# A change to a kernel

A Trainium2 kernel in raw Bass. Each change is traced through the code before it is run; then its result is given, and at the end why.

## The kernel

This version passes the check below. Parts that the changes do not touch are left out, as marked.

~~~python
import concourse.bass as bass
from concourse import mybir
from contextlib import ExitStack
F32 = mybir.dt.float32
BF16 = mybir.dt.bfloat16
I32 = mybir.dt.int32
U32 = mybir.dt.uint32
ALU = mybir.AluOpType
ACT = mybir.ActivationFunctionType
AX = mybir.AxisListType
P = 128
B, C, HW, PS = 32, 3, 96, 16
G = HW // PS
ED = 256
# ... lines 15 to 18 left out
S = NP + 1
TOK = B * S
NT = 10
QP = 64
PATCH_TILES = NT - 1
PAIRS = B // 2
# ... lines 25 to 29 left out
H1, DK, DC = 8, 128, 32
E1, FF1, SF = 16, 256, 1024
NU0, NU1 = (TOK + E0 * (UNIT0 - 1)) // UNIT0, (TOK + E1 * (UNIT1 - 1)) // UNIT1
NT0, NT1 = NU0 // UNITS0, NU1 // UNITS1
MOST = [(TOK + unit - 1) // unit for unit in (UNIT0, UNIT1)]
assert NU0 == NT0 * UNITS0 and NU1 == NT1 * UNITS1
BLOCKS = [(0, 512), (512, 512), (1024, TOK - 1024)]
class Chain:
    def __init__(self, engine, sem, per=None, start=0):
        self.engine, self.sem, self.per, self.start, self.base, self.n = engine, sem, per, start, start, 0
    def at(self, i):
        assert self.n in (0, self.per), (self.n, self.per)
        self.base, self.n = i * self.per + self.start, 0
    def did(self, ins):
        ins.then_inc(self.sem, 1)
        self.n += 1
    def wait(self):
        self.engine.wait_ge(self.sem, self.base + self.n)
def pipelined(engine, n, *stages):
    longest = max(delay for _, delay in stages)
    def step(at, r=None):
# ... lines 51 to 57 left out
    for at in range(2 * first):
# ... lines 59 to 62 left out
    for at in range(2 * (n // 2), n + longest):
# ... lines 64 to 66 left out
    for at in range(n + longest):
# ... lines 68 to 71 left out
def vit_tower(nc, a, out):
    ctx = ExitStack()
    with ctx:
        def sb(name, shape, dt=F32):
            return ctx.enter_context(nc.sbuf_tensor(name, shape, dt))[:]
# ... lines 77 to 86 left out
        xn = sb("xn", [P, NT, ED])
        xT = sb("xT", [P, KC, NT * P])
        ident = sb("ident", [P, P])
# ... lines 90 to 95 stand in the diff
        iota_e = sb("iota_e", [P, NU1])
        thresholds = sb("thresholds", [P, sum(MOST)])
        lower_e = sb("lower_e", [P, E1, E1])
# ... lines 99 to 122 left out
        iota_p = sb("iota_p", [P, 1])
# ... lines 124 to 126 left out
        of_tile = sb("of_tile", [P, NT, NT0])
        token_of = sb("token_of", [P, NT, 2, NT0], BF16)
# ... lines 129 to 144 left out
        keyT = sb("keyT", [P, H1 // 2, P])
        valO = sb("valO", [P, 2, ED])
        bias_o = sb("bias_o", [P, ED])
        KB = 256
        R1, R2, R3, RE = 0, 64 * KB, 96 * KB, 156 * KB
        arena = sb("arena", [P, RE])
        arena_ap = arena[:, :]
        class Area:
            def __init__(self, start, end):
                self.next, self.end = start, end
            def take(self, *shape):
                n = 1
                for x in shape:
                    n *= x
                v = arena_ap[:, self.next:self.next + n]
                self.next += n
                assert self.next <= self.end, (self.next, self.end)
                if len(shape) == 1:
                    return v
                names = "abcd"[:len(shape)]
                return v.rearrange(f"p ({' '.join(names)}) -> p {' '.join(names)}",
                                   **{c: s for c, s in zip(names, shape)})
# ... lines 167 to 170 left out
        wx = Area(R2 - 8 * KB, R2)
        qT, kT, vT, woe = (wx.take(KC, ED) for _ in range(4))
        wx = Area(R1 + 52 * KB, R2 - 8 * KB)
        woT = wx.take(KC, ED)
        tiled_v, tiled_o, blockM = (wx.take(P) for _ in range(3))
        prep = Area(R2, R3)
        wq_raw, wk_raw, wv_raw, wo_raw = (prep.take(KC, ED) for _ in range(4))
        late = Area(R3 + 32 * KB, RE)
# ... lines 179 to 192 stand in the diff
        x_a = emb.take(C, PS, HW)
        sparse_v = emb.take(16, P)
# ... lines 195 to 198 left out
        emb1 = Area(R1, R2 - 8 * KB)
# ... lines 200 to 205 left out
        pos_rows, added_rows = xn[:, NT - 2, :], xn[:, NT - 1, :]
        at0 = Area(R3, R3 + 32 * KB)
# ... lines 208 to 212 left out
        at0 = Area(R3 + 32 * KB, RE)
# ... lines 214 to 223 left out
        moe = Area(R3 + 32 * KB, RE)
        experts0 = rings(moe, FF0, FF0 // P)
        at1 = Area(R3, R3 + 32 * KB)
        lat_u = at1.take(B, QP)
        lat_k = at1.take(B * S + QP - S)
        keys = at1.take(H1 // 2, B * S)
        at1 = Area(R2, R3)
        ctx1T = at1.take(2, NT * P)
        lat_v = at1.take(2, 2, 2 * DC)
# ... lines 233 to 236 left out
        sh = Area(RE - 24 * KB, RE)
# ... lines 238 to 240 left out
        sh = Area(R3, RE - 24 * KB)
        sT = sh.take(SF // P, 512)
        sg = sh.take(2, 512)
        scratch1 = sh.next
        experts1 = rings(sh, 2 * FF1, FF1 // P)
        spare_down = sh.take(2, FF1 // P * ED)
        columns = xn.rearrange("p t e -> p (t e)")
# ... lines 248 to 254 left out
        for start, end, E, nu in ((scratch0, RE, E0, NU0), (scratch1, RE - 24 * KB, E1, NU1)):
# ... lines 256 to 317 left out
        loads["attn1b"] = [
            (uv_raw[0:DC, :], a["L1_attn_W_UV"]), (uv_raw[DC:DC + 1, :], row("L1_attn_b_UV")),
            (wo1_raw, rows("L1_attn_W_O")), (b_o[0:1, :], row("L1_attn_b_O"))]
# ... lines 321 to 337 left out
        def arrived(engine, name, n=None):
            engine.wait_ge(load_sem[name], 16 * (len(loads[name]) if n is None else n))
        (prep_zeroed, consts_ready, averages_ready, prep_mm, prep_out, tiled_ready, ln1_stats, ln1_sd,
         ln1_turned, ln1_columns, laid, patch_mm, patchT_ready, z_mm, z_taken, ln2_stats, ln2_sd, rows_added, added_stored, embedded,
         ln_stats, ln_sd, nmr_ready, xn_ready, xT_mm, xT_ready,
         qk_mm, sq_ready, var_mm, log_ready, inverse_ready, late_stats, qk_norm, khead_ready, at0_zeroed,
         v_mm, v_ready, q_ready, k_ready, s_mm, s_taken, p_exp, h_loaded, t_mm, pT_ready, c_mm,
         c_norm, heads_mm, yT_ready, o_mm, o_taken,
# ... lines 346 to 349 left out
         prep_zeroed consts_ready averages_ready prep_mm prep_out tiled_ready ln1_stats ln1_sd
         ln1_turned ln1_columns laid patch_mm patchT_ready z_mm z_taken ln2_stats ln2_sd rows_added added_stored embedded
         ln_stats ln_sd nmr_ready xn_ready xT_mm xT_ready
         qk_mm sq_ready var_mm log_ready inverse_ready late_stats qk_norm khead_ready at0_zeroed
         v_mm v_ready q_ready k_ready s_mm s_taken p_exp h_loaded t_mm pT_ready c_mm
         c_norm heads_mm yT_ready o_mm o_taken
# ... lines 356 to 377 left out
        rows_stored, columns_ready, token_mm, token_at_ready = [sem(n) for n in """
         rows_stored columns_ready token_mm token_at_ready""".split()]
        below_ready = sem("below_ready")
        QK = [(which, (c,), n) for n in range(2) for which in range(2) for c in range(KC)] + [
            (which, (0, 1), 2) for which in range(2)]
        def qk_columns(v):
# ... lines 384 to 390 stand in the diff
        def prep_bank(n):
            if FIRST <= n < REST:
                return 2 + n % 2
            return 7 if n < 0 or n % 2 == 0 else 6 if n < FIRST else 4
# ... lines 395 to 408 left out
        LAID = [PATCHES.index((c, t, 2)) for t in (0, G) for c in range(C)] + [len(PATCHES)]
# ... lines 410 to 416 left out
        def keys_before(pair):
            return 4 if 2 * pair + 1 < 13 else 8 if 2 * pair + 1 < 26 else 12
# ... lines 419 to 431 stand in the diff
                    engine.dma_start(dst, src).then_inc(load_sem[name], 16)
        block = ctx.enter_context(nc.Block())
        @block.sync
        def _(sp):
            load(sp, "proj", slice(0, 1))
            load(sp, "sparse")
            load(sp, "added")
            for c in range(C):
                load(sp, f"x_a{c}", slice(0, 2))
            load(sp, "x_b")
            sp.wait_ge(rows_added, 1)
            sp.dma_start(added, added_rows[0:S, :]).then_inc(added_stored, 16)
            load(sp, "attn0")
            sp.wait_ge(prep_zeroed, 1)
            sp.wait_ge(added_stored, 16)
            load(sp, "pos")
            load(sp, "small")
            zx = sorted_x1.rearrange("(n p) e -> p n e", p=P)
            for n in range(0, NT1, 8):
                m = min(8, NT1 - n)
                sp.dma_start(zx[:, n:n + m, :], zero.rearrange("p (o e) -> p o e", o=1).broadcast_to((P, m, ED)))\
                  .then_inc(zero_stored, 16)
            load(sp, "w2", slice(1, E0 // 2))
# ... lines 455 to 466 left out
            load(sp, "w1", slice(0, E0 // 2))
            sp.wait_ge(qk_norm, len(QK))
            load(sp, "w1", slice(E0 // 2, E0 - 2))
            sp.wait_ge(prep_out, prep_done(FIRST - 1))
            load(sp, "w1", slice(E0 - 2, E0 - 1))
            load(sp, "w2", slice(0, 1))
            def store_context(i):
                sp.wait_ge(c_norm, i + 1)
# ... lines 475 to 486 left out
            for i in range(PAIRS + 1):
                if i == PAIRS - 1:
                    sp.wait_ge(s_mm, PAIRS)
                    load(sp, "attn1a")
                if i < PAIRS:
                    store_context(i)
                if i:
# ... lines 494 to 500 stand in the diff
                def front(i, s, k):
                    sp.wait_ge(rows_mm[1], i)
                    sp.dma_start(rows_in[1][:, s:s + 1, :], xs[:, bass.ds(i, 1), :]).then_inc(rows_loaded[1][s], 16)
                sp.wait_ge(scattered, 16 * NT)
                pipelined(sp, NT1, (front, 0))
            def b2_rows(i, s, k):
                if i == 0:
                    sp.wait_ge(prep_mm, 1 + len(PREP))
                if i >= 2:
                    sp.wait_ge(y_stored[0][s], 16 * k)
                for q in range(UNITS0):
                    u = UNITS0 * i + q
                    e = sp.value_load(tile_e[0:1, 0, u:u + 1], min_val=0, max_val=E0 - 1)
                    sp.dma_start(rows_out[0][UNIT0 * q:UNIT0 * q + UNIT0, s, :],
                                 a["L0_ffn_b2"][bass.ds(e, 1), :].broadcast_to((UNIT0, ED))).then_inc(b2_loaded[s], 16)
# ... lines 516 to 518 left out
            load(sp, "shared_g")
            load(sp, "shared_up")
            for landed in gathered:
                sp.wait_ge(landed, 2 * 16)
            load(sp, "shared_d")
            load(sp, "gate_up", slice(0, GATE_UP_LATE[0]))
            sp.wait_ge(w_mm, 8)
            load(sp, "gate_up", slice(*GATE_UP_LATE))
            sp.wait_ge(w_mm, 12)
            load(sp, "gate_up", slice(GATE_UP_LATE[1], E1))
            sp.wait_ge(o1_mm, NT)
            load(sp, "down")
# ... lines 531 to 539 left out
        def _(pool):
            ch = Chain(pool, sem("pool_chain"))
# ... lines 542 to 544 left out
            def select(v, pattern, op, fill, base, mult):
                ch.did(pool.affine_select(out=v, in_=v, pattern=pattern, compare_op=op, fill=fill, base=base,
                                          channel_multiplier=mult))
# ... lines 548 to 565 left out
            ch.wait()
            pool.sem_inc(consts_ready, 1)
            ch.did(pool.iota(iota_j[:], pattern=[[1, P]], base=P * NT0, channel_multiplier=0,
# ... lines 569 to 574 stand in the diff
                .then_inc(rows_added, 1)
            zeroed(keyT[:], down_u[:], down_k[:], bias_u[:], bias_k[:], zero, h[:, NT - 1, :])
            ch.wait()
            for v, at in ((bias_u, DC), (bias_u, 64 + DC), (bias_k, 2 * DC)):
# ... lines 579 to 581 left out
            pool.sem_inc(prep_zeroed, 1)
# ... lines 583 to 592 left out
            pool.sem_inc(at0_zeroed, 1)
            def queries(i):
                v = qn[:, :, 2 * i:2 * i + 2, :].rearrange("p c j n -> p c (j n)")
                pool.tensor_scalar(v, v, q_w[:, 0:1], q_b[:, 0:1], ALU.mult, ALU.add).then_inc(q_ready, 1)
            def keys_of(i):
                if i >= 2:
                    pool.wait_ge(s_mm, i - 1)
                for c in range(KC):
                    pool.tensor_tensor(
                        out=k_ring[i % 2][:, c],
                        in0=kn[:, c, 2 * i:2 * i + 2, :].rearrange("p j (o n) -> p j o n", o=1)
                        .broadcast_to((P, 2, 4, S)),
                        in1=k_of[:].rearrange("p (o h q) -> p o h q", o=1, q=1).broadcast_to((P, 2, 4, S)),
                        op=ALU.mult).then_inc(k_ready, 1)
            arrived(pool, "small")
# ... lines 608 to 611 left out
            for i in range(PAIRS):
                keys_of(i)
                if i + 2 < PAIRS:
                    queries(i + 2)
            def store_tokens():
                for t in range(NT):
                    n = P if t < NT - 1 else B
                    pool.wait_ge(xn_ready, NT + t + 1)
                    pool.dma_start(rows0[P * t:P * t + n, :], xn[0:n, t, :]).then_inc(rows_stored, 16)
            def tokens_by_place():
                pool.wait_ge(below_ready, 1)
                ch.did(pool.tensor_tensor(out=of_tile[:], in0=below[:, :, 1:NT0 + 1], in1=below[:, :, 0:NT0],
                                          op=ALU.subtract))
                ch.wait()
# ... lines 626 to 633 stand in the diff
                    pool.wait_ge(rows_stored, 16 * NT)
                    pool.wait_ge(prep_mm, 1 + PREP.index("uk1") + 1)
                pool.wait_ge(rows_mm[0], i)
                pool.indirect_dma_start(
                    out=rows_in[0][:, i % 2, :], out_offset=None, in_=rows0,
                    in_offset=bass.IndirectOffsetOnAxis(ap=token_at[:, i:i + 1].bitcast(U32), axis=0))\
                    .then_inc(rows_loaded[0][i % 2], 16)
            def store_rows0(i):
                pool.wait_ge(y_ready[0], i + 1)
                pool.dma_start(sorted_y[0][P * i:P * i + P, :], rows_out[0][:, i % 2, :]).then_inc(y_stored[0][i % 2], 16)
            def scatter1():
                pool.wait_ge(slots_ready, 2)
                pool.wait_ge(zero_stored, 16 * ZEROS)
                for t in range(NT):
                    n = P if t < NT - 1 else B
                    pool.indirect_dma_start(
                        out=sorted_x1, out_offset=bass.IndirectOffsetOnAxis(
                            ap=slot[0:n, 1, t:t + 1].bitcast(U32), axis=0),
                        in_=xn[0:n, t, :], in_offset=None).then_inc(scattered, 16)
# ... lines 653 to 658 left out
            def gather(l):
                for s in range(2):
                    pool.wait_ge(y_stored[l][s], 16 * ((nt_of[l] + 1 - s) // 2))
                for t in range(NT):
                    n = P if t < NT - 1 else B
                    pool.indirect_dma_start(
                        out=xn[0:n, t, :], out_offset=None, in_=sorted_y[l],
                        in_offset=bass.IndirectOffsetOnAxis(ap=slot[0:n, l, t:t + 1].bitcast(U32), axis=0))\
                        .then_inc(gathered[t // 2], 16)
            store_tokens()
            tokens_by_place()
# ... lines 670 to 675 stand in the diff
            def normalise1(i):
                pool.wait_ge(p1_sum, i + 1)
                pv = p1_ring[:, i % 3, :, 0:S]
                pool.tensor_tensor(out=pv, in0=pv, in1=sm1[:, i % 3, :].rearrange("p (g o) -> p g o", o=1)
                                   .broadcast_to((P, 8, S)), op=ALU.mult).then_inc(p1_norm, 1)
            def add_bias(t):
                pool.tensor_tensor(out=h[:, t, :], in0=h[:, t, :], in1=bias_o[:], op=ALU.add).then_inc(bias_added, 1)
            pool.wait_ge(prep_out, prep_done(len(PREP) - 1))
# ... lines 684 to 686 left out
            for i in range(PAIRS):
# ... lines 688 to 694 left out
        def _(act):
            def evacuated(done, dst, src):
                act.activation(dst, src, ACT.Copy).then_inc(done, 1)
            load(act, "ln1")
            load(act, "proj", slice(1, 4))
            for c in range(C):
                load(act, f"x_a{c}", slice(2, 4))
# ... lines 702 to 709 left out
            def prep_out_of_psum(n):
                what = PREP[n]
                if what in ("v", "mix"):
                    return
                act.wait_ge(prep_mm, n + 2)
                src = bank(prep_bank(n))
                two = lambda v: v.rearrange("p k e -> p (k e)")
                if what in ("q", "k", "woT", "woe"):
                    dst = {"q": qT, "k": kT, "woT": woT, "woe": woe}[what]
                    evacuated(prep_out, two(dst), src)
                elif what == "router":
                    evacuated(prep_out, two(routerT1[:]), src[:, 0:KC * E1])
                elif what == "b1":
                    evacuated(prep_out, two(b1T[:]), src[:, 0:E0 * FF0 // P])
                elif what in ("uk0", "uk1"):
                    m = 4 * (what == "uk1")
                    evacuated(prep_out, two(ukT[:, m:m + 4, :]), src[:, 0:4 * (DC + 1)])
                elif what in ("uq", "uv"):
                    evacuated(prep_out, two(uqT if what == "uq" else uvT), src[:, 0:H1 * (DC + 1)])
                elif what == "keyT":
                    evacuated(prep_out, keyT[0:65].rearrange("p a (r n) -> p (a r) n", r=2)[:, :, 0:DC + 1],
                              src[0:65, 0:H1 * (DC + 1)].rearrange("p (g n) -> p g n", g=H1))
                elif what == "valO":
                    evacuated(prep_out, two(valO[:]), src)
                elif what == "bias_o":
                    evacuated(prep_out, bias_o[:], src[:, 0:ED])
            def lay(j):
                if j < C:
                    arrived(act, f"x_a{j}")
# ... lines 739 to 772 left out
            def xT_out(n, t):
                act.wait_ge(xT_mm, NT * n + t + 1)
# ... lines 775 to 782 left out
            act.wait_ge(prep_mm, 1)
# ... lines 784 to 832 left out
            for v in range(len(QK)):
# ... lines 834 to 838 left out
                if v == len(QK) - 2:
                    prep_out_of_psum(PREP.index("b1"))
            prep_out_of_psum(PREP.index("woT"))
            scale_keys(len(QK) - 2)
            scale_keys(len(QK) - 1)
            prep_out_of_psum(PREP.index("woe"))
            act.wait_ge(at0_zeroed, 1)
            def values(i):
# ... lines 847 to 849 left out
                for half in range(2):
                    r = slice(64 * half, 64 * half + S)
# ... lines 852 to 870 left out
            for at in range(PAIRS + DRAIN):
                if 1 <= at <= PAIRS:
# ... lines 873 to 875 left out
                if at < PAIRS:
# ... lines 877 to 883 left out
                if at == PAIRS:
# ... lines 885 to 888 left out
                if at == PAIRS + DRAIN - 2:
                    for t in range(4, 7):
                        xT_out(1, t)
                for n in PREP_AT.get(at, ()):
                    prep_out_of_psum(n)
            deviation(1, 2)
            for t in range(7, NT):
# ... lines 896 to 902 stand in the diff
            expert = {}
            def experts_of_bias(i, s, k):
                expert[i] = [act.value_load(tile_e[0:1, 0, u:u + 1], min_val=0, max_val=E0 - 1)
                             for u in range(UNITS0 * i, UNITS0 * i + UNITS0)]
            def xfront(i, s, k):
                act.wait_ge(rows_mm[0], i + 2)
# ... lines 909 to 914 stand in the diff
                for c in range(FF0 // P):
                    for q, e in enumerate(expert[i]):
# ... lines 917 to 983 left out
            def values1(i):
                act.wait_ge(lv_mm, i + 1)
                for half in range(2):
                    r = slice(64 * half, 64 * half + 64)
                    act.activation(lat_v[r, i % 2, :, DC * half:DC * half + DC],
                                   bank(6)[r, 0:2 * DC].rearrange("p (j d) -> p j d", j=2), ACT.Copy).then_inc(lv_ready, 1)
# ... lines 990 to 1061 left out
        def _(dve):
# ... lines 1063 to 1067 left out
            dve.sem_inc(hid_ready[1], 1)
# ... lines 1069 to 1099 left out
            dve.wait_ge(consts_ready, 1)
# ... lines 1101 to 1112 left out
            dve.scalar_tensor_tensor(out=wg_proj, in0=over(bank(5)[:, 0:ED], PC), scalar=-1.0 / PD, in1=wg_proj,
                                     op0=ALU.mult, op1=ALU.add).then_inc(averages_ready, 1)
# ... lines 1115 to 1118 left out
            def take_z(t):
                dve.wait_ge(z_mm, t + 1)
                if t == 0:
                    dve.wait_ge(ln1_sd, 1)
                    dve.wait_ge(prep_out, 1)
                if t == G:
                    dve.wait_ge(ln1_sd, 2)
                dve.scalar_tensor_tensor(out=xn[:, t, :], in0=bank(2 + t % G)[:, 0:ED], scalar=rstd[:, t:t + 1],
                                         in1=bias_z, op0=ALU.mult, op1=ALU.add).then_inc(z_taken, 1)
# ... lines 1128 to 1142 left out
            def embed(b):
# ... lines 1144 to 1153 left out
                if t1 == NT:
                    dve.sem_inc(embedded, 1)
# ... lines 1156 to 1161 left out
            def normalise(n, t0, t1):
                for t in range(t0, t1):
                    dve.tensor_scalar(xn[:, t, :], h[:, t, :], meanvar[:, t, 0:1], rstd[:, t:t + 1],
                                      ALU.subtract, ALU.mult).then_inc(xn_ready, 1)
# ... lines 1166 to 1175 left out
            def negate0(b):
# ... lines 1177 to 1179 left out
                dve.scalar_tensor_tensor(out=nmr[:, t0:t1], in0=meanvar[:, t0:t1, 0], scalar=-1.0, in1=rstd[:, t0:t1],
                                         op0=ALU.mult, op1=ALU.mult).then_inc(nmr_ready, 1)
            def take(t):
                take_z(t)
                z_stats(t)
# ... lines 1185 to 1232 left out
            def value_weights():
                dve.wait_ge(prep_mm, 1 + PREP.index("v") + 1)
# ... lines 1235 to 1241 left out
            def mixing():
                dve.wait_ge(prep_mm, 1 + MIX + 1)
                dve.scalar_tensor_tensor(out=blockM, in0=bank(7 - MIX % 2)[:, 0:P], scalar=1.0 / (P * P),
                                         in1=blk, op0=ALU.mult, op1=ALU.mult).then_inc(mixed, 1)
# ... lines 1246 to 1260 left out
            def soften(i):
# ... lines 1262 to 1267 left out
                dve.tensor_tensor(out=p_ring[:, i % 2, :, 0:S].rearrange("p (s g) n -> p s g n", s=2), in0=sc,
                                  in1=mx[:, i % 2, :].rearrange("p (s g o) -> p s g o", s=2, o=1)
                                  .broadcast_to((P, 2, 8, S)), op=ALU.subtract).then_inc(s_taken, 1)
            def contexts_out(i):
# ... lines 1272 to 1277 left out
                dve.tensor_tensor(out=ctx_ring[:, i % 2, :].rearrange("p (g d) -> p g d", d=HD0),
                                  in0=both[:, :, 0:HD0], in1=wide(sm[:, i % 2, :], HD0), op=ALU.mult).then_inc(c_norm, 1)
# ... lines 1280 to 1303 left out
            def route_top(l):
# ... lines 1305 to 1311 left out
                if l:
                    dve.sem_inc(top_ready, 1)
# ... lines 1314 to 1327 left out
                dve.sem_inc(onehot_ready, 1)
# ... lines 1329 to 1354 left out
            def columns_of_tokens():
                dve.scalar_tensor_tensor(out=below[:], in0=over(iota_e[:, 0:NT0 + 1], NT), scalar=float(P),
                                         in1=wide(slot_f[:], NT0 + 1), op0=ALU.mult, op1=ALU.is_gt).then_inc(below_ready, 1)
# ... lines 1358 to 1363 left out
                dve.tensor_tensor(out=at_column, in0=over(iota_j[:], NT), in1=wide(column[:], P), op=ALU.is_equal)\
                   .then_inc(columns_ready, 1)
            def tokens_at():
                dve.wait_ge(token_mm, 1)
                ch.did(dve.tensor_reduce(token_f[:], bank(6)[:, 0:2 * NT0].rearrange("p (c i) -> p i c", c=2), axis=AX.X,
                                         op=ALU.add))
                ch.wait()
                dve.tensor_copy(token_at[:], token_f[:]).then_inc(token_at_ready, 1)
            def route_units(l):
                E, nu = e_of[l], nu_of[l]
                tl, bs, en = tiles_e[:, 0:E], base_e[:, 0:E], end_e[:, 0:E]
                ch.did(dve.tensor_tensor(out=en, in0=bs, in1=tl, op=ALU.add))
# ... lines 1376 to 1379 left out
                ch.did(dve.tensor_reduce(tile_e_f[0:1, 0:nu], tile_cmp[l], axis=AX.X, op=ALU.add))
# ... lines 1381 to 1384 left out
                dve.sem_inc(slots_ready, 1)
            route_top(0)
            dve.wait_ge(gate_ready, 1)
            ch.did(dve.tensor_reduce(weight[:], logits[:, :, 0:E0], axis=AX.X, op=ALU.add))
# ... lines 1389 to 1396 left out
            def add_gated(src, t):
                return dve.scalar_tensor_tensor(out=h[:, t, :], in0=src, scalar=weight[:, t:t + 1],
                                                in1=h[:, t, :], op0=ALU.mult, op1=ALU.add)
            expert = {}
            def spare_of(l):
# ... lines 1402 to 1405 left out
                def body(i, s, k):
                    if i == 0:
                        arrived(dve, ("w1", "gate_up")[l])
                        dve.wait_ge((rows_stored, scattered)[l], 16 * NT)
# ... lines 1410 to 1418 left out
            def spare_w2(i):
                if i == 0:
                    arrived(dve, "w2")
# ... lines 1422 to 1425 left out
                n = FF0 // P * ED
                dve.tensor_copy(spare_out[0][i == NT0 - 1][0], w2[:, bass.ds(expert[i] * n, n)])\
                   .then_inc(spare_out_ready[0], 1)
            def take_hid0(i, s, k):
                dve.wait_ge(hidT_mm[0], i)
                for half in range(2):
                    dve.wait_ge(hid_mm[0], i * 2 + half + 1)
                    dve.tensor_copy(hid[0][:, s, 512 * half:512 * half + 512], bank(2 + half)).then_inc(hid_ready[0], 1)
            def take_y0(i, s, k):
                dve.wait_ge(y_mm[0], i + 2)
                dve.wait_ge(b2_loaded[s], 16 * UNITS0 * (k + 1))
                dve.tensor_tensor(out=rows_out[0][:, s, :], in0=rows_out[0][:, s, :], in1=bank(6)[:, 0:ED], op=ALU.add)\
# ... lines 1438 to 1445 left out
            for at in range(NT0 + 2):
# ... lines 1447 to 1451 left out
                    spares0(at, at % 2, at // 2)
                if at == NT0:
# ... lines 1454 to 1459 stand in the diff
            dve.sem_inc(at1_zeroed, 1)
            def add_experts(t0, t1):
                for t in range(t0, t1):
                    dve.wait_ge(gathered[t // 2], 2 * 16)
                    ch.did(add_gated(xn[:, t, :], t))
# ... lines 1465 to 1484 left out
            def sums1(i):
                dve.wait_ge(p1_exp, i + 1)
                ch.did(dve.tensor_reduce(sm1[:, i % 3, :], p1_ring[:, i % 3, :, 0:S], axis=AX.X, op=ALU.add))
                ch.wait()
                dve.reciprocal(sm1[:, i % 3, :], sm1[:, i % 3, :]).then_inc(p1_sum, 1)
            def add_heads1(t):
# ... lines 1491 to 1493 left out
                dve.tensor_tensor(out=h[0:m, t, :], in0=h[0:m, t, :], in1=bank(5)[0:m, 0:ED], op=ALU.add)\
                   .then_inc(o_taken, 1)
            for at in range(PAIRS + HEADS1 + 1):
                if 1 <= at <= PAIRS:
                    sums1(at - 1)
                if at < PAIRS:
# ... lines 1500 to 1509 left out
            def shared_part(v):
# ... lines 1511 to 1514 left out
                dve.tensor_tensor(out=sT[:, f, 0:n], in0=bank(up_bank(v))[:, 0:n], in1=sg[:, v % 2, 0:n],
                                  op=ALU.mult).then_inc(sT_ready, 1)
# ... lines 1517 to 1521 left out
            def shared_out(bl):
                c0, n = BLOCKS[bl]
                for t in range(c0 // P, (c0 + n + P - 1) // P):
                    m = min(P, TOK - t * P)
                    dve.wait_ge(sho_mm, t + 1)
                    dve.tensor_tensor(out=h[0:m, t, :], in0=h[0:m, t, :], in1=bank(4 + t % 4)[0:m, 0:ED], op=ALU.add)\
                       .then_inc(sho_taken, 1)
            for v in range(SF // P):
# ... lines 1530 to 1534 left out
                if v == 3:
                    dve.wait_ge(gate_ready, 2)
                    dve.wait_ge(xT_mm, 4 * NT)
                    for t in range(NT):
                        ch.did(dve.tensor_scalar(xn[:, t, :], xn[:, t, :], weight[:, t:t + 1], None, ALU.mult))
# ... lines 1540 to 1546 left out
            def take_hid1(i, s, k):
                dve.wait_ge(hidT_mm[1], i)
                dve.wait_ge(silu1, i + 1)
                dve.tensor_tensor(out=hid[1][:, s, FF1:2 * FF1], in0=bank(2 + s)[:, FF1:2 * FF1], in1=hid[1][:, s, 0:FF1],
                                  op=ALU.mult).then_inc(hid_ready[1], 1)
# ... lines 1552 to 1554 left out
            for t in range(NT):
                m = P if t < NT - 1 else B
                dve.wait_ge(gathered[t // 2], 4 * 16)
                dve.tensor_tensor(out=h[0:m, t, :], in0=h[0:m, t, :], in1=xn[0:m, t, :], op=ALU.add)\
# ... lines 1559 to 1564 left out
        def _(pe):
            def product(dst, terms):
                for n, (l, r) in enumerate(terms):
                    last = pe.matmul(dst, l, r, start=n == 0, stop=n == len(terms) - 1)
                return last
            for ahead in (*rows_mm, *hidT_mm, *y_mm):
                pe.sem_inc(ahead, 1)
            pe.wait_ge(consts_ready, 2)
            def turned(dst, src, ident_n=P):
                return pe.transpose(dst, src, ident[0:ident_n, 0:ident_n])
            def prep_step(n):
                what = PREP[n]
                if n == 0:
                    arrived(pe, "attn0")
                    pe.wait_ge(prep_zeroed, 1)
                    pe.wait_ge(averages_ready, 1)
                    pe.wait_ge(prep_out, 1)
                elif what == "uk0":
                    arrived(pe, "attn1a")
# ... lines 1584 to 1589 stand in the diff
                    u = 5 if what == "v" else 4
                    pe.wait_ge(qk_norm, u + 1)
                if n >= 2:
                    if n - 2 == MIX:
                        pe.wait_ge(mixed, 2)
                    if n - 2 == PREP.index("v"):
                        pe.wait_ge(mixed, 1)
                    pe.wait_ge(prep_out, prep_done(n - 2))
# ... lines 1598 to 1614 left out
                elif what in ("uk0", "uk1"):
                    for m in range(4):
                        hd = m + 4 * (what == "uk1")
                        last = turned(b[:, (DC + 1) * m:(DC + 1) * (m + 1)], uk_raw[0:DC + 1, DK * hd:DK * hd + DK],
                                      DC + 1)
                elif what in ("uq", "uv"):
                    w = uq_raw if what == "uq" else uv_raw
                    for hd in range(H1):
                        last = turned(b[:, (DC + 1) * hd:(DC + 1) * (hd + 1)], w[0:DC + 1, DK * hd:DK * hd + DK],
                                      DC + 1)
                elif what == "keyT":
                    pe.wait_ge(prep_out, prep_done(n - 1))
                    for hd in range(H1):
                        o = (DC + 1) * hd
                        pe.matmul(b[0:DC, o:o + DC + 1], ukT[:, hd, 0:DC], uqT[:, hd, :], start=True, stop=True)
                        pe.matmul(b[DC:2 * DC, o:o + DC + 1], qr_raw[0:DC + 1, hd, :], ident[0:DC + 1, 0:DC + 1],
                                  start=True, stop=True)
                        last = pe.matmul(b[64:65, o:o + DC + 1], ukT[:, hd, DC:DC + 1], uqT[:, hd, :],
                                         start=True, stop=True)
                elif what == "valO":
                    pe.wait_ge(prep_out, prep_done(n - 1))
                    for hd in range(H1):
                        r, half = 32 * (hd // 2), hd % 2
# ... lines 1638 to 1645 stand in the diff
                elif what == "woe":
                    pe.wait_ge(mixed, 2)
                    for m in range(KC):
                        last = pe.matmul(b[:, ED * m:ED * m + ED], blockM, woT[:, m, :], start=True, stop=True)
                last.then_inc(prep_mm, 1)
            def patches_in(u):
# ... lines 1652 to 1654 left out
                if u in LAID:
                    pe.wait_ge(laid, LAID.index(u) + 1)
                ring = patch[:, LAID_BY[u] % 2]
                for q in range(2 * m):
                    dst = bank(u % 2)[:, P * q:P * q + P]
                    chunk = slice(P * (q % 2), P * (q % 2) + P)
# ... lines 1661 to 1671 left out
            def turn_normed(n, t):
# ... lines 1673 to 1675 left out
                for k in range(KC):
                    last = turned(bank((2 if n >= 2 else 0) + t % 2)[:, P * k:P * k + P], xn[:, t, P * k:P * k + P])
                last.then_inc(xT_mm, 1)
            arrived(pe, "ln1")
# ... lines 1680 to 1683 left out
            arrived(pe, "proj")
            product(bank(5)[:, 0:ED], [(ln1_cols[:, f // 2, f % 2:f % 2 + 1].broadcast_to((P, P)), w_proj[:, f, :])
# ... lines 1686 to 1690 left out
            product(bank(7)[:, 0:ED], [(ln1_cols[:, f // 2, 2 + f % 2:3 + f % 2].broadcast_to((P, P)), w_proj[:, f, :])
                                       for f in range(PC)] + [(ones_row[0:1, :], b_proj[0:1, :])]).then_inc(prep_mm, 1)
            pe.wait_ge(averages_ready, 2)
            pe.wait_ge(prep_out, 1)
# ... lines 1695 to 1743 left out
            pe.wait_ge(prep_out, prep_done(EARLY - 1))
# ... lines 1745 to 1769 left out
            def scores0(i):
                pe.wait_ge(q_ready, min(i + 2, PAIRS))
# ... lines 1772 to 1790 left out
            def context0(i):
                pe.wait_ge(pT_ready, i + 1)
                pe.wait_ge(v_ready, 2 * i + 2)
                if i:
                    pe.wait_ge(c_norm, i)
# ... lines 1796 to 1826 left out
            pe.wait_ge(prep_out, prep_done(FIRST - 1))
            for at in range(PAIRS + DRAIN):
                if at == 0:
                    values0(0)
                if at < PAIRS:
                    scores0(at)
                if 1 <= at <= PAIRS:
# ... lines 1834 to 1836 left out
                if 1 <= at < PAIRS:
                    values0(at)
                if 1 <= at <= PAIRS:
# ... lines 1840 to 1843 left out
                if at == PAIRS:
                    pe.wait_ge(s_taken, PAIRS)
                    turn_and_route(0)
                if at == PAIRS + DRAIN - 2:
                    turn_and_route(1)
                for n in PREP_AT.get(at, ()):
                    prep_step(n)
            turn_and_route(2)
            pe.wait_ge(xT_ready, 2 * NT)
            def turn_shared_weights(v0, v1):
                for v in range(v0, v1):
                    arrived(pe, ("shared_g", "shared_up", "shared_d")[v // 4])
# ... lines 1856 to 1878 left out
            def tokens_by_place():
                pe.wait_ge(columns_ready, 3)
                for t in range(NT):
                    n = P if t < NT - 1 else B
                    last = pe.matmul(bank(6)[:, 0:2 * NT0], at_column[0:n, t, :],
                                     token_of[0:n, t].rearrange("p c i -> p (c i)"), start=t == 0, stop=t == NT - 1)
# ... lines 1885 to 1894 stand in the diff
            expert = [{}, {}]
            def expert_of(l):
                def body(i, s, k):
                    expert[l][i] = pe.value_load(tile_e[0:1, l, P // unit_of[l] * i:P // unit_of[l] * i + 1], min_val=0, max_val=e_of[l] - 1)
                return body
            def by_units(dst, lefts, weights, e, per, step, spares):
                unit = P // (1 + len(spares))
                for c, left in enumerate(lefts):
                    rights = [weights[:, bass.ds(e * per + step * c, dst.shape[1])]] + [
                        v[:, step * c:step * c + dst.shape[1]] for v in spares]
                    for q, right in enumerate(rights):
                        r = slice(unit * q, unit * q + unit)
# ... lines 1907 to 1937 left out
            for at in range(NT0 + 2):
# ... lines 1939 to 1945 left out
                    hidden0(at - 1, (at - 1) % 2, (at - 1) // 2)
                if at == NT0:
# ... lines 1948 to 1953 stand in the diff
                pe.wait_ge(xT_ready, 2 * NT + LATENT_TILES[bl][1])
                if v == 2:
                    pe.wait_ge(lat_ready, 2)
                product(bank(LATENT_BANK[v])[:, 0:n], [((down_u, down_k)[which][:, k, :], xT[:, k, c0:c0 + n])
                                                       for k in range(KC)]).then_inc(lat_mm, 1)
            def keys1(v):
# ... lines 1960 to 1963 left out
                pe.matmul(bank(KEY_BANK[v])[:, 0:n], keyT[:, v % 4, :], lat_k[:, c0:c0 + n], start=True, stop=True)\
# ... lines 1965 to 1990 left out
            def scores1(i):
# ... lines 1992 to 1994 left out
                for j in range(2):
                    for half in range(2):
                        r = slice(64 * half, 64 * half + 64)
# ... lines 1998 to 2001 left out
            def values1(i):
                if i:
                    pe.wait_ge(lv_ready, 2 * i)
                for j in range(2):
                    at = S * (2 * i + j)
                    for half in range(2):
                        last = pe.matmul(bank(6)[64 * half:64 * half + 64, DC * j:DC * j + DC], lat_k[0:DC, at:at + QP],
                                         ident[0:DC, 0:DC], start=True, stop=True)
# ... lines 2010 to 2137 left out
~~~

## The check

Each version is built for the chip and then run in the instruction-level simulator with its race detector on. The run must end, and the outputs must be finite and agree with the reference within bounds. A version can fail by a data race, a semaphore race, a deadlock, NaN or inf, wrong values, a read of memory that it has not written, or a refusal by the build. The simulator fills memory that was never written with NaN and refuses most reads of bytes that still belong to an earlier tile. The race detector takes semaphore waits and drains, with what follows from them, as order. Queue order serves between TensorE's matmuls and transposes, except in the row-tile case below; on another engine it does not order a compute instruction's write after an earlier compute instruction's read, whatever the distance. It also counts as data races, when nothing orders them, two engines on one PSUM bank and 32-partition quadrant, reads included; two matmuls from different row tiles of one tiling mode into one bank and quadrant; and two Pool instructions in which different Q7 cores both read or both write the same 16 partitions, the cores being counted from each operand's start partition. A wait on an engine's compute instruction covers its earlier compute instructions. Most reads of SBUF or PSUM bytes last written under another tensor's name are refused, padding included.

## Change 1, to the kernel above

~~~diff
--- before.py
+++ after.py
@@ -90,6 +90,7 @@
         block16 = sb("block16", [P, 8, 16])
         centre = sb("centre", [P, P])
         average = sb("average", [P, P])
+        ones_col = sb("ones_col", [P, 1])
         ones_row = sb("ones_row", [1, P])
         before = sb("before", [P, P], BF16)
         ones16 = sb("ones16", [P, P], BF16)
@@ -179,14 +180,15 @@
         uk_raw, uq_raw = (late.take(H1 * DK) for _ in range(2))
         qr_raw = late.take(H1, DC)
         uv_raw = late.take(H1 * DK)
-        wo1_raw = late.take(H1, ED)
+        assert late.next <= R3 + 54 * KB
+        late.next = R3 + 54 * KB
         uvT = late.take(H1, DC + 1)
-        b_o = late.take(ED)
         assert late.next <= R3 + 56 * KB
         late.next = R3 + 56 * KB
         ukT = late.take(H1, DC + 1)
         uqT = late.take(H1, DC + 1)
         scratch0 = late.next
+        wo1_raw, b_o, o_part = xn[:, 0:H1, :], xn[:, H1, :], xn[:, H1 + 1, :]
         squares = Area(R1 + 32 * KB, R2 - 8 * KB)
         sq = squares.take(10, 512)
         emb = Area(R3, RE)
@@ -384,7 +386,7 @@
             return len(QK[v][1]) * BLOCKS[QK[v][2]][1]
         SCALE0, SCALE1 = HD0 ** -0.5, (DK + DC) ** -0.5
         PREP = ["q", "k", "v", "b1", "woT", "mix", "woe", "uk0", "uk1", "uq", "router", "keyT", "uv", "valO", "bias_o"]
-        EARLY, FIRST, REST = PREP.index("v"), PREP.index("uk0"), PREP.index("uv")
+        EARLY, FIRST, REST = PREP.index("v"), PREP.index("uk0"), PREP.index("keyT")
         MIX = PREP.index("mix")
         def prep_done(n):
             return 1 + n + 1 - (n >= MIX) - (n >= PREP.index("v"))
@@ -419,13 +421,13 @@
         def turned_at(t1):
             return max(LAST_PAIR[t1 - 1] + HEADS1 + 2, len(FILL))
         LATENTS = [(which, bl) for bl in range(len(BLOCKS)) for which in range(2)]
+        CONSTS = 2
         e_of = [E0, E1]
         nt_of = [NT0, NT1]
         nu_of = [NU0, NU1]
         unit_of = [UNIT0, UNIT1]
         ZEROS = (NT1 + 7) // 8
-        PREP_AT = {PAIRS + 1: range(FIRST, FIRST + 2), PAIRS + 2: range(FIRST + 2, FIRST + 4),
-                   PAIRS + 3: range(FIRST + 4, REST)}
+        PREP_AT = {PAIRS + 1: range(FIRST, FIRST + 2), PAIRS + 2: range(FIRST + 2, REST)}
         def load(engine, name, part=slice(None)):
             with nc.allow_non_contiguous_dma(reason="columns of a few vectors"):
                 for dst, src in loads[name][part]:
@@ -494,7 +496,10 @@
                     load_heads(i - 1)
             load(sp, "w2", slice(E0 // 2, E0))
             sp.wait_ge(o_mm, NT)
-            load(sp, "attn1b")
+            load(sp, "attn1b", slice(0, 2))
+            sp.wait_ge(xT_mm, 2 * NT)
+            sp.wait_ge(rows_stored, 16 * NT)
+            load(sp, "attn1b", slice(2, 4))
             load(sp, "w1", slice(E0 - 1, E0))
             def experts1_rows():
                 xs = sorted_x1.rearrange("(t p) e -> p t e", p=P)
@@ -569,6 +574,7 @@
                              allow_small_or_imprecise_dtypes=True))
             ch.did(pool.iota(iota_p[:], pattern=[[0, 1]], base=0, channel_multiplier=1,
                              allow_small_or_imprecise_dtypes=True))
+            ch.did(pool.memset(ones_col[:], 1.0))
             pool.memset(ones_row[:], 1.0).then_inc(consts_ready, 1)
             arrived(pool, "added")
             pool.tensor_tensor(out=added_rows[0:S, :], in0=added_rows[0:S, :], in1=pos_rows[0:S, :], op=ALU.add)\
@@ -626,8 +632,20 @@
                 pool.tensor_tensor(out=token_of[:, :, 0, :], in0=of_tile[:],
                                    in1=thresholds[:, 0:UNITS0 * NT:UNITS0].rearrange("p (t o) -> p t o", o=1).broadcast_to((P, NT, NT0)),
                                    op=ALU.mult).then_inc(columns_ready, 1)
-                pool.tensor_scalar(token_of[:, :, 1, :], of_tile[:], iota_p[:, 0:1], None, ALU.mult)\
-                    .then_inc(columns_ready, 1)
+                pool.tensor_tensor(out=token_of[:, :, 1, :], in0=of_tile[:],
+                                   in1=iota_p[:].rearrange("p (t o) -> p t o", o=1).broadcast_to((P, NT, NT0)),
+                                   op=ALU.mult).then_inc(columns_ready, 1)
+            def sum_bias_of_values():
+                pool.wait_ge(prep_out, prep_done(PREP.index("uv")))
+                arrived(pool, "attn1b")
+                for hd in range(H1):
+                    ch.did(pool.tensor_tensor(out=o_part if hd else bias_o[:], in0=wo1_raw[:, hd, :],
+                                              in1=uvT[:, hd, DC:DC + 1].broadcast_to((P, ED)), op=ALU.mult))
+                    ch.wait()
+                    if hd:
+                        ch.did(pool.tensor_tensor(out=bias_o[:], in0=bias_o[:], in1=o_part, op=ALU.add))
+                        ch.wait()
+                pool.sem_inc(consts_ready, 1)
             def rows_of_tile(i):
                 if i == 0:
                     pool.wait_ge(token_at_ready, 1)
@@ -670,6 +688,8 @@
             for at in range(NT0 + 4):
                 if at < NT0:
                     rows_of_tile(at)
+                if at == 2:
+                    sum_bias_of_values()
                 if at >= 4:
                     store_rows0(at - 4)
             gather(0)
@@ -896,7 +916,7 @@
                 xT_out(1, t)
             act.wait_ge(top_ready, 1)
             act.activation(logits[:, :, 0:E0], logits[:, :, 0:E0], ACT.Exp).then_inc(gate_ready, 1)
-            for n in range(REST, len(PREP)):
+            for n in range(REST, len(PREP) - 1):
                 prep_out_of_psum(n)
             act.preload_act_table_set("gelu_and_others")
             act.wait_ge(slots_ready, 1)
@@ -909,6 +929,8 @@
                 act.activation(rowsT[0][:, s], bank(0)[:, 0:KC * P].rearrange("p (k n) -> p k n", k=KC), ACT.Copy)\
                    .then_inc(rowsT_ready[0], 1)
             def xback(i, s, k):
+                if i == 6:
+                    prep_out_of_psum(len(PREP) - 1)
                 act.wait_ge(hidT_mm[0], i + 2)
                 act.wait_ge(y_mm[0], i)
                 b1f = b1T[:, :, :].rearrange("p e c -> p (e c)")
@@ -1454,6 +1476,7 @@
                     spare_w2(NT0 - 1)
                 if at >= 2:
                     take_y0(at - 2, at % 2, (at - 2) // 2)
+            dve.wait_ge(prep_mm, 1 + len(PREP))
             for v in (lat_u, lat_k[:, B * S:], p1_ring, lat_v):
                 ch.did(dve.memset(v, 0.0))
             ch.wait()
@@ -1584,6 +1607,7 @@
                     pe.wait_ge(pT_ready, PAIRS)
                 elif what == "uv":
                     arrived(pe, "attn1b")
+                    pe.wait_ge(c_norm, PAIRS)
                 elif what == "b1":
                     arrived(pe, "small")
                 if what in ("v", "b1"):
@@ -1638,8 +1662,9 @@
                         last = pe.matmul(b[r:r + 32, ED * half:ED * half + ED], uvT[:, hd, 0:DC], wo1_raw[:, hd, :],
                                          start=True, stop=True)
                 elif what == "bias_o":
-                    last = product(b[:, 0:ED], [(uvT[:, hd, DC:DC + 1].broadcast_to((P, P)), wo1_raw[:, hd, :])
-                                                for hd in range(H1)] + [(ones_row[0:1, :], b_o[0:1, :])])
+                    pe.wait_ge(consts_ready, CONSTS + 1)
+                    last = product(b[:, 0:ED], [(ones_col[:, 0:1].broadcast_to((P, P)), bias_o[:]),
+                                                (ones_row[0:1, :], b_o[0:1, :])])
                 elif what == "mix":
                     pe.wait_ge(tiled_ready, 1)
                     last = pe.matmul(b[:, 0:P], tiled_o[0:H0, :], tiled_v[0:H0, :], start=True, stop=True)
@@ -1885,10 +1910,10 @@
                 last.then_inc(token_mm, 1)
             route(0)
             prep_step(REST)
+            tokens_by_place()
             prep_step(REST + 1)
-            tokens_by_place()
             prep_step(REST + 2)
-            pe.wait_ge(prep_out, prep_done(len(PREP) - 1))
+            pe.wait_ge(prep_out, prep_done(len(PREP) - 2))
             pe.wait_ge(slots_ready, 1)
             arrived(pe, "w1")
             arrived(pe, "w2")
@@ -1948,6 +1973,8 @@
                     turn_hidden0(NT0 - 1, (NT0 - 1) % 2, (NT0 - 1) // 2)
                 if at >= 2:
                     out0(at - 2, at % 2, (at - 2) // 2)
+                if at == 6:
+                    prep_step(len(PREP) - 1)
             def latent(v):
                 which, bl = LATENTS[v]
                 c0, n = IMAGE_BLOCKS[bl]
~~~

### Trace

1. Hunks in order.
 - New `ones_col`, [P,1].
 - `late` drops `wo1_raw` and `b_o`. `uvT` starts at R3+54 KB. `wo1_raw`, `b_o` and `o_part` become rows 0:8, 8 and 9 of `xn`.
 - `REST` becomes the index of keyT, so keyT changes bank.
 - `CONSTS = 2`. `PREP_AT` stops before keyT.
 - SP splits `attn1b`; its second half waits `xT_mm` and `rows_stored`.
 - Pool memsets `ones_col`. `token_of[:, :, 1, :]` uses a broadcast `tensor_tensor`.
 - New `sum_bias_of_values`, called at trip 2 of the Pool expert loop.
 - ACT leaves out bias_o before the loop and evacuates it in `xback(6)`.
 - DVE waits `prep_mm` for `1 + len(PREP)` after its expert loop.
 - PE: uv waits `c_norm`; bias_o becomes two products behind `consts_ready`; `tokens_by_place` moves before uv; the pre-loop wait drops to `prep_done(len(PREP) - 2)`; bias_o runs at trip 6 of the expert loop.

2. PREP arithmetic. The indices are q 0, k 1, v 2, b1 3, woT 4, mix 5, woe 6, uk0 7, uk1 8, uq 9, router 10, keyT 11, uv 12, valO 13, bias_o 14, so `len(PREP)` is 15. `prep_bank` now gives keyT bank 4, uv 7, valO 4, bias_o 7. ACT uses the same function, so reader and writer agree. `prep_done(12)` is 14-2 = 12, `prep_done(13)` is 13 and `prep_done(14)` is 14. ACT still evacuates in PREP order, so these counts keep their meaning.

3. Layout of `late`. `uk_raw`, `uq_raw`, `qr_raw` and `uv_raw` take 1024+1024+256+1024 = 3328 floats, below 22 KB = 5632 floats. `uvT` takes 8*33 = 264 of the 512 floats before R3+56 KB. Both assertions hold.

4. New operands. `ones_col` is written before the `ones_row` memset that increments `consts_ready`, and PE waits 2 at its start. Is the Pool chain's completion covered by that increment? A wait on an engine's compute instruction covers its earlier compute instructions under the check, so the write is ordered. The broadcast of `iota_p` and the Pool products read SBUF only, which is legal for that engine. `o_part` is written and then read with `ch.wait()` between.

5. `consts_ready`. The Pool raises it to 2 before, and `sum_bias_of_values` adds one. PE waits `CONSTS + 1` = 3, so only that last increment can satisfy it.

6. Does the Pool sum itself hang? It waits `prep_out` 12 and all of `attn1b`. PE issues uv before the expert loop, and ACT evacuates it before its own loop. The second half of `attn1b` waits for the second round of transposes and for the token stores, which come earlier on PE and Pool. Both waits are met, and `rows_of_tile(2)` needs only early PE trips.

7. Moving bias_o into the loop raises a question: who else waits for the whole PREP list? `prep_mm` starts with one increment from the `bank(7)` product, then each `prep_step` ends with `last.then_inc(prep_mm, 1)`. After valO it is 1+14 = 15. Only bias_o brings it to 16.

8. A waiter for 16 is in the unchanged SP code: `if i == 0: sp.wait_ge(prep_mm, 1 + len(PREP))` in `b2_rows`. No hunk alters it. Before the change bias_o was issued ahead of the PE expert loop. Now it is issued at `if at == 6: prep_step(len(PREP) - 1)`. So the b2 rows of tile 0 cannot be requested until PE finishes its trip 6.

9. Does PE reach trip 6 without them? At trip 2 DVE runs `take_y0(0)`, which waits `dve.wait_ge(b2_loaded[s], 16 * UNITS0 * (k + 1))` with s=0, k=0. The printed increments of `b2_loaded` come from `b2_rows`, whose first call is blocked on 16. DVE executes its program in order, so it stays at trip 2.

10. PE trip 2 issues `out0(0)`, whose y is read from `bank(6)` by `take_y0(0)`. Trip 3 issues `out0(1)` and trip 6 issues `out0(4)` before the new `prep_step`. Every `take_y0` reads the same `bank(6)`, so `out0(1)` must be held until DVE has taken tile 0. The wait inside `out0` is left out. Is there a second dependency that does not rest on it?

11. The hidden values give one. `take_hid0` copies `bank(2 + half)` into `hid[0][:, s, ...]` and raises `hid_ready[0]`. PE must turn those copies into hidT before the output product of the same tile. With DVE stopped at trip 2 it has taken at most the first few tiles. The products of tile 4, needed by `out0(4)` at trip 6, use copies that DVE never makes. The exact `hid_ready` wait line is left out, but the dataflow through `hid` requires it.

12. The cycle is SP `b2_rows(0)` on bias_o's increment, PE bias_o on trip 6, trip 6 on DVE past trip 2, and DVE trip 2 on `b2_loaded[0]` from SP. Pool does not break it: `store_rows0` needs `y_ready`, which comes after `take_y0`. ACT does not raise `prep_mm` either.

13. The remaining new place is `wo1_raw` over `xn`. The unchanged DVE spare code waits `(rows_stored, scattered)[l]` at its first trip, which suggests that spare weights are put into `xn` once its rows are stored. `columns = xn.rearrange(...)` points the same way. If so, these DVE writes would meet the Pool's reads of `wo1_raw` with nothing ordering them. The destination lines are left out, so this remains a possible race. Bank 7 inside the loop cannot be judged either.

14. Weighing: the cycle follows from printed waits and the dataflow through `hid`, and holds on every schedule. The overlap in `xn` is plausible but its lines are unseen. The run should stop with SP waiting for `prep_mm` 16 while it stands at 15, and DVE waiting for `b2_loaded`. The forecast is a deadlock.

Verdict before the run: it deadlocks (chance of passing: 4 in 100).

### Result

The version failed with a data race.

~~~text
RaceCondition: Single-core race (core 0)
WRITE(xn) without proper synchronization with prior op READ(xn) which is Pool instruction #107, but this WRITE is only synchronized with Pool instructions through #103.
Prior Instruction I-919 :  PL TensorTensor wait:S[ld_attn1b]>=64 out=[dt.float32@bias_o_set:[[256, 128], [1, 256]]] in=[dt.float32@xn_set:[[2560, 128], [1, 256]], dt.float32@arena_set+38432:[[39936, 128], [0, 256]]] op=AluOpType.mult  update:S[pool_chain]++1
Current Instruction I-5113 : DVE TensorCopy out=[dt.float32@xn_set:[[2560, 128], [1, 2048]]] in=[dt.float32@arena_set:R[DVE_tmp_5118][[39936, 128], [1, 2048]]]  update:S[spare_out_ready0]++1
~~~

## Trying a fix

Step 13 found it: DVE I-5113 overwrites `xn` columns 0:2048 while Pool #107, I-919, reads `wo1_raw`; DVE is ordered only through #103. `spare_w2` must wait for the sum's `consts_ready`. Steps 8 to 12 show `b2_rows` also needs 15, since bias_o no longer reads the late area.

~~~diff
--- before.py
+++ after.py
@@ -511,5 +511,5 @@
             def b2_rows(i, s, k):
                 if i == 0:
-                    sp.wait_ge(prep_mm, 1 + len(PREP))
+                    sp.wait_ge(prep_mm, len(PREP))
                 if i >= 2:
                     sp.wait_ge(y_stored[0][s], 16 * k)
@@ -1441,4 +1441,5 @@
             def spare_w2(i):
                 if i == 0:
+                    dve.wait_ge(consts_ready, CONSTS + 1)
                     arrived(dve, "w2")
                 if i == NT0 - 1:
~~~

The third `consts_ready` increment follows all Pool reads of `wo1_raw`, so the DVE copy is ordered. Pool needs only the first row transposes to reach the sum, so the new wait should close no cycle. Count 15 means valO is done and frees the b2 load before trip 6. Unseen risks are bank 7 in the expert loop, a left-out waiter for 16, and whether `uvT` lies beyond the expert rings. A pass is likely. Chance of passing: 80 in 100.

The patched version passed the check.

The patched version passed, so the run confirms the two waits together; neither was tested alone, and nothing was run on a chip. The patch cures the race: the first `w2` copy into `xn` now follows the Pool sum, which takes away their overlap. The move into `xn` and the late bias_o stay. That `spare_w2(0)` comes before every other copy into these rows rests on left-out calls.

## Why change 1 failed

The rule is the check's: a write must be ordered after another engine's earlier read of the same bytes, by waits, drains or what follows from them. Before the change `wo1_raw` lay in the arena and there was no Pool sum to read these rows of `xn`, and the waits then in place were enough for the check.

The likely second fault is a circular wait: an engine may not wait for a count whose last increment needs that engine's own later work. Before the change bias_o was issued ahead of PE's expert loop. The first run stopped at the race, so the cycle was never seen in a run; it rests on the trace.

A chip could be harmed by the race: the Trainium skill's architecture page calls unsynced concurrent access to the same memory a real hazard, and Pool could multiply `w2` data.

The trace in hindsight. Step 13 named the right place but left it as only possible, and step 14 ranked it behind the cycle. The expression for the size of the copy was printed, `n = FF0 // P * ED`, and so was its guard `arrived(dve, "w2")`; the value of `FF0` and the destination were left out, and the message supplies both. Listing the waiters for the third increment of `consts_ready` would have shown only PE in the printed code.

Step 14 put the cycle first as if nothing could fail sooner. Steps 8 to 12 followed DVE to `take_y0(0)` at trip 2 without asking what DVE writes before it stops there; step 13 itself had named spare writes. The message shows that a spare copy was reached.

The counts of 15 and 16 on `prep_mm` in step 7 recount correctly. The cycle is likely a second fault that the race hid. The patched version does not have it: `b2_rows` there waits for `len(PREP)` = 15, which PE reaches with valO before its expert loop.

To carry over. When a buffer is moved onto another tensor's rows, list every later writer of those rows and check that each is ordered, by a wait or by what follows from one, after the reads of the moved buffer. Before ranking a deadlock first, check what the stuck engine has already written.
